# Gated sequence mixer followed by six windowed-attention transformer layers

A Trainium2 kernel in raw Bass, and a series of changes to it. Each change is traced through the code, then its result is given.

The first part works through `UNITS` = 8 units of 512 columns on PE, ACT and DVE, each engine running its own instruction stream and ordered only by semaphores. For each unit PE writes gate rows to `TP` and scores to `SCX` (the banks `SC[0]`, `SC[1]`, `QKV[0]`, `QKV[1]`), DVE and ACT turn them into weights in `gexp`, and `mixed_values` multiplies these with `st_v` into `OT`. DVE's `second_part` normalises the result, adds it to `xtok` and writes a layer-normalised copy to `st_x`, which PE transposes into `OT[0]` and ACT copies to `xT`. The semaphore `second_step` counts this chain with 26 increments per unit, while `first_step` counts the weights of the unit after it. Six transformer layers then run on `xT`, with projections, attention and feed-forward work pipelined over 32 tiles.

## The inputs

The reference program's inputs, by name, type and shape:

~~~text
x: float32 [64, 64, 128]
ctx_1024: float32 [64, 64, 128]
L0_xattn_igate_kernel: float32 [384, 4]
L0_xattn_igate_bias: float32 [4]
L0_xattn_fgate_kernel: float32 [384, 4]
L0_xattn_fgate_bias: float32 [4]
L0_xattn_outnorm_scale: float32 [128]
L0_ffn_Wqkv: float32 [6, 128, 3072]
L0_ffn_q_scale: float32 [6, 64]
L0_ffn_k_scale: float32 [6, 64]
L0_ffn_Wo: float32 [6, 1024, 128]
L0_ffn_ln_g: float32 [6, 128]
L0_ffn_ln_b: float32 [6, 128]
L0_ffn_W1: float32 [6, 128, 682]
L0_ffn_b1: float32 [6, 682]
L0_ffn_W2: float32 [6, 341, 128]
L0_ffn_b2: float32 [6, 128]
~~~

## The kernel

This version passes the check below. Parts that the changes do not touch are left out, as marked.

~~~python
from contextlib import ExitStack
import numpy as np
import concourse.bass as bass
from concourse import mybir
F32 = mybir.dt.float32
F32R = mybir.dt.float32r
BF16 = mybir.dt.bfloat16
I32 = mybir.dt.int32
ALU = mybir.AluOpType
ACT = mybir.ActivationFunctionType
AX_X = mybir.AxisListType.X
NSEQ, S, D = 64, 64, 128
NPAIR = NSEQ // 2
TOK = 2 * S
NTOK = NSEQ * S
NTILE = NPAIR
NQUAD = NTILE // 2
DEPTH, HEADS, DH = 6, 16, 64
INNER = HEADS * DH
XH = 4
XD = D // XH
FF = 341
FCH = [128, 128, FF - 256]
WINDOW = 32
NVEC = 9
MASKED = -1.0e30
MAGIC = float(0x5F3759DF)
WCOL = [0, INNER, 512, INNER + 512, 2 * INNER, 2 * INNER + 512]
UNITS = 8
LSTEPS, GSTEPS, ASTEPS, BSTEPS, BNORM = 8, 4, 6, 26, 16
SSTEPS = 14
def constants():
    half = np.arange(0, DH, 2, dtype=np.float64)
    inv_freq = 1.0 / 10000.0 ** (half / DH)
    t = np.arange(S, dtype=np.float64)
    freqs = np.concatenate([t[:, None] * inv_freq[None]] * 2, -1)
    base = (half + 0.4 * DH) / (1.4 * DH)
    scale = np.concatenate([base[None] ** ((t - S // 2) / (WINDOW // 2))[:, None]] * 2, -1)
    sign = np.where(np.arange(DH) < DH // 2, -1.0, 1.0)[None]
    rot = np.stack([8 * np.cos(freqs) * scale, 8 * sign * np.sin(freqs) * scale,
                    np.cos(freqs) / scale, sign * np.sin(freqs) / scale], 1)
    rot = np.tile(rot, (2, 1, 1)).astype(np.float32).reshape(TOK, 4 * DH)
    i, j = np.arange(S)[:, None], np.arange(S)[None]
    band = np.where((j <= i) & (j >= i - WINDOW), 0.0, MASKED).astype(np.float32)
    band = np.tile(band, (2, 8))
    causal = np.tile(np.where(i <= j, 0.0, MASKED).astype(np.float32), (2, 1))
    return rot, band, causal
def transformer_program(nc, x, ctx_in, wgate, bgate, outnorm, wqkv, qscale, kscale, wo, w1, w2, vec,
                        rot_c, band_c, causal_c, out):
    with ExitStack() as stack:
        def sb(name, shape, dt=F32):
            return stack.enter_context(nc.sbuf_tensor(name, shape, dt))
        def bank(name):
            return stack.enter_context(nc.psum_tensor(name, [128, 512], F32))
        def sem(name):
            return stack.enter_context(nc.semaphore(name))
        QKV = [bank("qkv0"), bank("qkv1")]
        TP = [bank("tp0"), bank("tp1")]
        SC = [bank("sc0"), bank("sc1")]
        OT = [bank("ot0"), bank("ot1")]
        SCX = [SC[0], SC[1], QKV[0], QKV[1]]
# ... lines 62 to 131 left out
        psm = sb("psm", [128, 12, 16])
        ld_x, ld_ctx, ld_small = sem("ld_x"), sem("ld_ctx"), sem("ld_small")
        ld_wqkv, ld_wo, ld_ffn = sem("ld_wqkv"), sem("ld_wo"), sem("ld_ffn")
        stored = sem("stored")
        const_made, const_init = sem("const_made"), sem("const_init")
        small_ready = sem("small_ready")
        norm_step, gate_step, scan_step, first_step, second_step = map(
            sem, ("norm_step", "gate_step", "scan_step", "first_step", "second_step"))
        ctx_staged, kept, scored, staged, mixed = map(sem, ("ctx_staged", "kept", "scored", "staged", "mixed"))
        qkv_mm, t_mm, s_mm, pt_mm, pv_mm, wo_mm = map(sem, ("qkv_mm", "t_mm", "s_mm", "pt_mm", "pv_mm", "wo_mm"))
        centre_mm, var_mm, w1_mm, w2_mm = map(sem, ("centre_mm", "var_mm", "w1_mm", "w2_mm"))
        qk_sq, qkv_evac, qkt_evac, e_exp, pt_evac, ot_evac = map(
            sem, ("qk_sq", "qkv_evac", "qkt_evac", "e_exp", "pt_evac", "ot_evac"))
        fsq_done, fln_done, frs_done, gelu_done, whi_done = map(
            sem, ("fsq_done", "fln_done", "frs_done", "gelu_done", "whi_done"))
        ss_red, newton, qn_ready, u_ready, s_max, s_sub, e_sum, e_inv = map(
            sem, ("ss_red", "newton", "qn_ready", "u_ready", "s_max", "s_sub", "e_sum", "e_inv"))
        resid, xs_half, xs_ready, fx_ready, fn_step, fxn_ready, h_ready, ffn_done = map(
            sem, ("resid", "xs_half", "xs_ready", "fx_ready", "fn_step", "fxn_ready", "h_ready", "ffn_done"))
# ... lines 151 to 153 left out
        ST = [psm[:, k, :] for k in range(12)]
        HALVES = (slice(0, 64), slice(64, 128))
        def bc(ap, n):
            return ap.unsqueeze(2).broadcast_to([ap.shape[0], ap.shape[1], n])
        def mid(ap, n):
            return ap.unsqueeze(1).broadcast_to([ap.shape[0], n, ap.shape[1]])
        def g3(ap, n):
            return ap.rearrange("p (a n) -> p a n", n=n)
        def views(k, width):
            cols = bass.ds(k * width, width) if not isinstance(k, int) else slice(k * width, k * width + width)
            return xT[0:64, cols], g3(xT[64:128, cols], S)[:, :, 0:S - 1]
        def late(t):
            return g3(t[64:128, :], S)[:, :, 1:S]
        block = stack.enter_context(nc.Block())
        @block.sync
        def _(sp):
            xv = x.rearrange("(p t) d -> t p d", t=TOK)
            cv = ctx_in.rearrange("(p t) d -> t p d", t=TOK)
            for k in range(2):
                sl = slice(k * 2048, (k + 1) * 2048)
                sp.dma_start(g3(xtok[:, sl], D), xv[:, k * 16:(k + 1) * 16, :]).then_inc(ld_x, 16)
                sp.dma_start(g3(ctok[:, sl], D), cv[:, k * 16:(k + 1) * 16, :]).then_inc(ld_ctx, 16)
            sp.dma_start(wg[:], wgate.rearrange("(k p) g -> p k g", p=128)).then_inc(ld_small, 16)
# ... lines 177 to 191 left out
            with sp.Fori(0, DEPTH - 1) as L:
                sp.wait_ge(whi_done, 6 * L + 6)
                sp.wait_ge(wlo_done, 6 * L + 6)
                sp.dma_start(w_raw[:], wqkv[bass.ds(L + 1, 1)].rearrange("o p n -> (o p) n")).then_inc(ld_wqkv, 16)
                sp.wait_ge(wo_mm, NTILE * L + NTILE)
                sp.dma_start(wo_s[:], wo[bass.ds(L + 1, 1)].rearrange("o p k n -> (o p) k n")).then_inc(ld_wo, 16)
                sp.wait_ge(w2_mm, NQUAD * L + NQUAD)
                sp.dma_start(w1_s[:], w1[bass.ds(L + 1, 1)].rearrange("o p n -> (o p) n")).then_inc(ld_ffn, 16)
# ... lines 200 to 206 left out
        def _(pool):
# ... lines 208 to 216 left out
            def rotate(n, i, first=False):
# ... lines 218 to 223 left out
                pool.wait_ge(u_ready, 4 * n + i + 1)
                gps.tensor_tensor(tr[:, i, :], tr[:, i, :], ur[:, i, :], ALU.add).then_inc(rot_ready, 1)
            def normalise(m, g):
                pool.wait_ge(e_inv, 2 * m + g + 1)
                gps.tensor_tensor(g3(es[:, g, :], S), g3(es[:, g, :], S), bc(sinv[:, g, :], S),
                                  ALU.mult).then_inc(pn_ready, 1)
            def step(n, a=True, b=True, first=False):
                if b:
                    normalise(n - 1, 0)
                if a:
                    rotate(n, 0, first)
                    rotate(n, 1, first)
                if b:
                    normalise(n - 1, 1)
                if a:
                    rotate(n, 2, first)
                    rotate(n, 3, first)
# ... lines 241 to 247 left out
        def _(pe):
            mm = nc.tensor.matmul
            def carry_wait(col=0):
                mm(OT[0][:, col:col + 1], identb[:], identb[:, 0:1], start=True, stop=True)
            def stage_transposes(u, first=False):
                pe.wait_ge(norm_step, LSTEPS * u + LSTEPS)
                pe.wait_ge(ctx_staged, u + 1)
                if not first:
                    pe.wait_ge(kept, u)
                for bk, src in zip(TP, (st_x, st_c)):
                    for k in range(4):
                        last = nc.tensor.transpose(bk[:, k * 128:(k + 1) * 128], src[:, k * 128:(k + 1) * 128], ident[:])
                last.then_inc(gate_step, 1)
            def gate_products(u):
                pe.wait_ge(gate_step, GSTEPS * u + 2)
                for k in range(4):
                    mm(SC[0][:, 8 * k:8 * k + 8], st_xT[:, k * 128:(k + 1) * 128], wg[:, 0, :], start=True, stop=False)
                    last = mm(SC[0][:, 8 * k:8 * k + 8], st_cT[:, k * 128:(k + 1) * 128], wg_kv[:], start=False, stop=True)
                last.then_inc(gate_step, 1)
            pe.wait_ge(const_made, 6)
            pe.wait_ge(small_ready, 1)
            stage_transposes(0, first=True)
            with pe.Fori(0, UNITS - 1) as u:
                gate_products(u)
                stage_transposes(u + 1)
            gate_products(UNITS - 1)
            pe.wait_ge(scan_step, 6)
            nc.tensor.transpose(TP[0][:, 0:128], gpk[:, 3, :], ident[:])
            nc.tensor.transpose(TP[0][:, 128:256], gpk[:, 0, :], ident[:]).then_inc(scan_step, 1)
            pe.wait_ge(scan_step, 12)
            nc.tensor.transpose(TP[1][:, 0:128], gro[:, 3, :], ident[:])
            nc.tensor.transpose(TP[1][:, 128:256], gro[:, 6, :], ident[:]).then_inc(scan_step, 1)
            def gate_rows_and_scores(u):
                pe.wait_ge(first_step, ASTEPS * u + 1)
                for k in range(4):
                    for h in range(XH):
                        for b in range(2):
                            c = k * XH + h
                            o = (k % 2) * 256 + h * 64
                            last = mm(TP[k // 2][HALVES[b], o:o + 64], st_sel[:, c:c + 1].broadcast_to([128, 64]),
                                      gro[:, 5, 64 * b:64 * b + 64], start=True, stop=True)
                last.then_inc(first_step, 1)
                for k in range(4):
                    for b in range(2):
                        for h in range(XH):
                            c = k * 128 + 64 * b
                            last = mm(SCX[h][HALVES[b], k * 64:k * 64 + 64], st_cT[32 * h:32 * h + 32, c:c + 64],
                                      st_xT[32 * h:32 * h + 32, c:c + 64], start=True, stop=True,
                                      tile_position=(32 * h, 64 * b))
                last.then_inc(scored, 1)
            def mixed_values(u):
                pe.wait_ge(first_step, ASTEPS * u + ASTEPS)
                pe.wait_ge(staged, u + 1)
                carry_wait()
                for k in range(4):
                    for h in range(XH):
                        for b in range(2):
                            c = k * XH + h
                            o = (k % 2) * 132 + h * 33
                            last = mm(OT[k // 2][HALVES[b], o:o + 33], gexp[HALVES[b], c * 64:(c + 1) * 64],
                                      st_v[HALVES[b], c, :], start=True, stop=True)
                last.then_inc(second_step, 1)
            def mixed_transposes(u):
                pe.wait_ge(second_step, BSTEPS * u + 24)
                for k in range(4):
                    last = nc.tensor.transpose(OT[0][:, k * 128:(k + 1) * 128], st_x[:, k * 128:(k + 1) * 128], ident[:])
                last.then_inc(second_step, 1)
            gate_rows_and_scores(0)
            with pe.Fori(0, UNITS - 1) as u:
                mixed_values(u)
                gate_rows_and_scores(u + 1)
                mixed_transposes(u)
            mixed_values(UNITS - 1)
            mixed_transposes(UNITS - 1)
            def project(n, par, i, first=False, layer=None):
                if layer is not None:
                    pe.wait_ge(whi_done, 6 * layer + i + 1)
                    pe.wait_ge(wlo_done, 6 * layer + i + 1)
                if not first or i >= 2:
                    pe.wait_ge(qkv_evac, 6 * n + i - 1)
                bk = QKV[i % 2]
                xh, xl = (t[:, par * 128:(par + 1) * 128] for t in (xs_hi, xs_lo))
                wh, wl = (t[:, WCOL[i]:WCOL[i] + 512] for t in (w_hi, w_lo))
                mm(bk[:], xh, wh, start=True, stop=False)
                mm(bk[:], xh, wl, start=False, stop=False)
                mm(bk[:], xl, wh, start=False, stop=True).then_inc(qkv_mm, 1)
            def transposes(m, i, first):
                if not first and i in (0, 3):
# ... lines 336 to 390 left out
            def ffn_centre(f, scored):
                pe.wait_ge(s_sub, scored)
                pe.wait_ge(fx_ready, f + 1)
                mm(SC[1][:, 0:256], centring[:], fx[:], start=True, stop=True).then_inc(centre_mm, 1)
            def ffn_var(f):
                pe.wait_ge(fsq_done, f + 1)
                mm(SC[1][:, 256:512], ones[:], fsq[:], start=True, stop=True).then_inc(var_mm, 1)
# ... lines 398 to 412 left out
            def step(n, par, L, a=True, b=True, c=True, up=None, down=None, first=False, b_first=False, c_first=False,
                     layer=None, ffn_layer=None):
                m, t = n - 1, n - 2
                if a:
                    pe.wait_ge(xs_ready, n + 1)
                    project(n, par, 0, first, layer)
                if c:
                    prob_transposes(t, 0)
                if a:
                    project(n, par, 1, first, layer)
                if b:
                    transposes(m, 0, b_first)
                if a:
                    project(n, par, 2, first, layer)
                if down is not None:
                    ffn_down(down, 2 * m - 1)
                if b:
                    transposes(m, 1, b_first)
                if a:
                    project(n, par, 3, first, layer)
                if c:
                    values(t, 0, par, c_first)
                if up is not None:
                    ffn_centre(up, 2 * m)
                if c:
                    prob_transposes(t, 1, b)
                if b:
                    scores(m, 0, b_first, down=down)
                if up is not None:
                    ffn_var(up)
                if b:
                    transposes(m, 2, b_first)
                if c:
                    values(t, 1, par, c_first)
                if b:
                    transposes(m, 3, b_first)
                if a:
                    project(n, par, 4, first, layer)
                if b:
                    scores(m, 1, b_first, up=up)
                if c:
                    out_product(t, L)
                if a:
                    project(n, par, 5, first, layer)
                if up is not None:
                    ffn_up(up, L if ffn_layer is None else ffn_layer, t)
# ... lines 459 to 492 left out
        def _(act):
            fn = nc.scalar.activation
            EPS = cst[:, 0:1]
            ONE = cst[:, 1:2]
            act.wait_ge(const_made, 6)
            act.wait_ge(ld_ctx, 32)
            def exp_ln_tables():
                nc.scalar.preload_act_table_set("natural_log_exp_and_others")
            exp_ln_tables()
            def ln_square(step, base):
                act.wait_ge(step, base + 3)
                fn(psq[:], st_x[:], ACT.Square).then_inc(step, 1)
            def ln_rstd(step, base):
                act.wait_ge(step, base + 5)
                fn(ST[2][:, 0:4], ST[2][:, 0:4], ACT.Ln, bias=EPS, scale=1.0 / D).then_inc(step, 1)
                act.wait_ge(step, base + 6)
                fn(ST[2][:, 0:4], ST[2][:, 0:4], ACT.Exp, scale=-0.5).then_inc(step, 1)
            def to_products(u):
                act.wait_ge(gate_step, GSTEPS * u + 1)
                nc.scalar.copy(st_xT[:], TP[0][:])
                nc.scalar.copy(st_cT[:], TP[1][:]).then_inc(gate_step, 1)
            def keep(u):
                nc.scalar.copy(xlT[:, bass.ds(u * 512, 512)], TP[0][:])
                nc.scalar.copy(xT[:, bass.ds(u * 512, 512)], TP[1][:]).then_inc(kept, 1)
            nc.scalar.copy(st_c[:], ctok[:, 0:512]).then_inc(ctx_staged, 1)
            ln_square(norm_step, 0)
            ln_rstd(norm_step, 0)
            with act.Fori(0, UNITS - 1) as u:
                to_products(u)
                ln_square(norm_step, LSTEPS * u + LSTEPS)
                nc.scalar.copy(st_c[:], ctok[:, bass.ds(u * 512 + 512, 512)]).then_inc(ctx_staged, 1)
                ln_rstd(norm_step, LSTEPS * u + LSTEPS)
                keep(u)
# ... lines 526 to 533 left out
            fn(em_tok[:], TP[1][:, 128:256], ACT.Exp).then_inc(scan_step, 1)
            def first_operands(u):
                act.wait_ge(first_step, ASTEPS * u)
                nc.scalar.copy(ST[7][:, 0:1], ident[:, 0:1])
                nc.scalar.copy(st_xT[:], xlT[:, bass.ds(u * 512, 512)])
                nc.scalar.copy(st_cT[:], xT[:, bass.ds(u * 512, 512)])
                nc.scalar.copy(st_a[:], a_tok[:, bass.ds(u * 16, 16)])
                nc.scalar.copy(st_sel[:], ident[:, bass.ds(u * 16, 16)]).then_inc(first_step, 1)
            def second_operands(u):
                nc.scalar.copy(st_v[:, :, 0:XD], g3(ctok[:, bass.ds(u * 512, 512)], XD))
                nc.scalar.copy(st_em[:], em_tok[:, bass.ds(u * 16, 16)]).then_inc(staged, 1)
            def weights_exp(u):
                act.wait_ge(first_step, ASTEPS * u + 4)
                fn(gexp[:], gexp[:], ACT.Exp).then_inc(first_step, 1)
            def second_part(u, meanwhile=None):
                base = BSTEPS * u
                act.wait_ge(second_step, base + 9)
                fn(psq[:], hmix[:], ACT.Square).then_inc(second_step, 1)
                if meanwhile is not None:
                    weights_exp(meanwhile)
                act.wait_ge(second_step, base + 11)
                fn(ST[5][:], ST[5][:], ACT.Ln, bias=EPS, scale=1.0 / XD).then_inc(second_step, 1)
                act.wait_ge(second_step, base + 12)
                fn(ST[5][:], ST[5][:], ACT.Exp, scale=-0.5).then_inc(second_step, 1)
                ln_square(second_step, base + BNORM)
                ln_rstd(second_step, base + BNORM)
                act.wait_ge(second_step, base + 25)
                nc.scalar.copy(ST[9][:, 0:1], ident[:, 0:1])
                nc.scalar.copy(xT[:, bass.ds(u * 512, 512)], OT[0][:]).then_inc(second_step, 1)
            act.wait_ge(scan_step, SSTEPS)
            nc.scalar.copy(st_xT[:], xlT[:, 0:512])
            nc.scalar.copy(st_cT[:], xT[:, 0:512])
            nc.scalar.copy(st_a[:], a_tok[:, 0:16])
            nc.scalar.copy(st_sel[:], ident[:, 0:16]).then_inc(first_step, 1)
            second_operands(0)
            weights_exp(0)
            with act.Fori(0, UNITS - 1) as u:
                first_operands(u + 1)
                second_part(u, meanwhile=u + 1)
                second_operands(u + 1)
            second_part(UNITS - 1)
            def split_hi(L, i, first=False):
                if i == 0:
                    act.wait_ge(ld_wqkv, 16 * L + 16)
                if not first:
                    act.wait_ge(qkv_mm, 6 * NTILE * L - 5 + i)
                sl = slice(WCOL[i], WCOL[i] + 512)
                nc.scalar.copy(w_hi[:, sl], w_raw[:, sl]).then_inc(whi_done, 1)
            def stationary_hi(n, par, local, early=False):
                if not early:
                    act.wait_ge(qkv_mm, 6 * n - 6)
                    act.wait_ge(xs_ready, n - 1)
                lo, hi = views(local, 128)
                half = slice(par * 128, par * 128 + 128)
                nc.scalar.copy(xs_hi[0:64, half], lo)
                nc.scalar.copy(late(xs_hi[:, half]), hi).then_inc(xs_half, 1)
            def ffn_input(f, q):
                act.wait_ge(resid, 2 * f + 2)
                lo, hi = views(q, 256)
                nc.scalar.copy(fx[0:64, :], lo)
                nc.scalar.copy(late(fx), hi).then_inc(fx_ready, 1)
            def square_qk(n, i, first):
                act.wait_ge(qkv_mm, 6 * n + i + 1)
                if not first or i >= 2:
                    act.wait_ge(ss_red, 4 * n + i - 1)
                fn(sq[:, i % 2, :], QKV[i % 2][:], ACT.Square).then_inc(qk_sq, 1)
            def evacuate_qk(n, i, first):
                if not first:
                    act.wait_ge(qn_ready, 4 * n + i - 3)
                nc.scalar.copy(raw[:, i, :], QKV[i % 2][:]).then_inc(qkv_evac, 1)
            def evacuate_v(n, i, par, early):
                act.wait_ge(qkv_mm, 6 * n + i + 1)
                if not early and i == 4:
                    act.wait_ge(pv_mm, 2 * n - 2)
                nc.scalar.copy(vt[:, par, (i - 4) * 512:(i - 3) * 512], QKV[i % 2][:]).then_inc(qkv_evac, 1)
            def evacuate_t(m, i, first):
                act.wait_ge(t_mm, 4 * m + i + 1)
                if not first:
                    act.wait_ge(s_mm, 2 * m - 1 + i // 2)
                dst = (qT, kT)[i % 2]
                nc.scalar.copy(dst[:, i // 2, :, :].rearrange("p k n -> p (k n)"), TP[i % 2][:]).then_inc(qkt_evac, 1)
            def exponent(m, g):
                act.wait_ge(s_sub, 2 * m + g + 1)
                fn(es[:, g, :], es[:, g, :], ACT.Exp).then_inc(e_exp, 1)
            def evacuate_pt(m, g, first):
                act.wait_ge(pt_mm, 2 * m + g + 1)
                if not first:
                    act.wait_ge(pv_mm, 2 * m - 1 + g)
                nc.scalar.copy(pT[:, g, :, :].rearrange("p k n -> p (k n)"), TP[g][:]).then_inc(pt_evac, 1)
            def evacuate_ot(m, first):
                act.wait_ge(pv_mm, 2 * m + 2)
# ... lines 625 to 629 left out
            def ffn_square(f):
                act.wait_ge(centre_mm, f + 1)
                fn(fsq[:], SC[1][:, 0:256], ACT.Square).then_inc(fsq_done, 1)
            def ffn_rstd(f):
                act.wait_ge(var_mm, f + 1)
                fn(fln[:], SC[1][:, 256:512], ACT.Ln, bias=EPS).then_inc(fln_done, 1)
                act.wait_ge(fln_done, f + 1)
                fn(frs[:], fln[:], ACT.Exp, scale=-0.5).then_inc(frs_done, 1)
            def ffn_gelu(f, L):
                act.wait_ge(vec_ready, L + 1)
                for c in range(3):
                    if c != 1:
                        act.wait_ge(w1_mm, 3 * f + 1 + c // 2)
                    src = OT[0][:, c * 256:(c + 1) * 256] if c < 2 else OT[1][0:FCH[2], 0:256]
                    fn(fh[0:FCH[c], c, :], src, ACT.Gelu, bias=vecs[0:FCH[c], 6 + c:7 + c]).then_inc(gelu_done, 1)
            def step(n, par, L, a=True, b=True, c=True, up=None, first=False, b_first=False, c_first=False,
                     early=False, split=None, nxt=None, up_q=None):
                m, t = n - 1, n - 2
                def hi(*chunks):
                    if split is not None:
                        for i in chunks:
                            split_hi(split, i, first)
                hi(0, 1)
                if a:
                    square_qk(n, 0, first)
                if c:
                    evacuate_pt(t, 0, c_first)
                hi(2)
                if a:
                    evacuate_qk(n, 0, first)
                    square_qk(n, 1, first)
                    evacuate_qk(n, 1, first)
                hi(3)
                if b:
                    evacuate_t(m, 0, b_first)
                if a:
                    square_qk(n, 2, first)
                if b:
                    evacuate_t(m, 1, b_first)
                if a:
                    square_qk(n, 3, first)
                if up is not None:
                    ffn_input(up, up_q)
                hi(4)
                if a:
                    evacuate_qk(n, 2, first)
                hi(5)
                if up is not None:
                    ffn_square(up)
                if c:
                    evacuate_pt(t, 1, c_first)
                if a:
                    evacuate_qk(n, 3, first)
                if nxt is not None:
                    stationary_hi(n + 1, 1 - par, nxt, early=first)
                if up is not None:
                    ffn_rstd(up)
                if par == 1:
                    exp_ln_tables()
                if b:
                    evacuate_t(m, 2, b_first)
                    exponent(m, 0)
                    evacuate_t(m, 3, b_first)
                if c:
                    evacuate_ot(t, c_first)
                if a:
                    evacuate_v(n, 4, par, early)
                    evacuate_v(n, 5, par, early)
                if b:
                    exponent(m, 1)
                if up is not None:
                    ffn_gelu(up, L)
            act.wait_ge(small_ready, 1)
            act.wait_ge(second_step, UNITS * BSTEPS)
            stationary_hi(0, 0, 0, early=True)
            step(0, 0, 0, b=False, c=False, first=True, early=True, split=0, nxt=1)
            step(1, 1, 0, c=False, b_first=True, early=True, nxt=2)
            step(2, 0, 0, c_first=True, nxt=3)
            step(3, 1, 0, nxt=4)
            with act.Fori(2, NQUAD) as q:
                step(2 * q, 0, 0, up=q - 2, up_q=q - 2, nxt=2 * q + 1)
                step(2 * q + 1, 1, 0, nxt=(2 * q + 2) % NTILE)
            with act.Fori(1, DEPTH) as L:
# ... lines 713 to 729 left out
        def _(dve):
# ... lines 731 to 735 left out
            v.memset(gro[:, 7, :], 0.0).then_inc(const_made, 1)
            dve.wait_ge(ld_small, 16 * 13)
            dve.wait_ge(const_made, 6)
            v.tensor_copy(band[:], band_f[:])
            v.tensor_copy(identb[:], ident[:])
            tt(centring[:], ident[:], ones[:], ALU.subtract)
            v.tensor_copy(vecs[:], vecs_all[:, 0:NVEC]).then_inc(vec_ready, 1)
            tt(tabs[:], rot_base[:], scales[:, 0, :, :].rearrange("p a b -> p (a b)"), ALU.mult).then_inc(tabs_ready, 1)
            tt(wg_kv[:], wg[:, 1, :], wg[:, 2, :], ALU.add).then_inc(small_ready, 1)
            def ln_sums(step, base, xs, free=None, between=None):
                if base is not None:
                    dve.wait_ge(step, base)
                    v.memset(ST[8][:, 0:1], 0.0)
                else:
                    base = 0
                v.tensor_reduce(ST[0][:, 0:4], g3(xs, D), AX_X, ALU.add).then_inc(step, 1)
                dve.wait_ge(step, base + 1)
                ts(ST[1][:, 0:4], ST[0][:, 0:4], 1.0 / D, None, ALU.mult).then_inc(step, 1)
                dve.wait_ge(step, base + 2)
                if free is not None:
                    dve.wait_ge(gate_step, free)
                    v.memset(ST[8][:, 0:1], 0.0)
                tt(g3(st_x[:], D), g3(xs, D), bc(ST[1][:, 0:4], D), ALU.subtract).then_inc(step, 1)
                if between is not None:
                    between()
                dve.wait_ge(step, base + 4)
                v.tensor_reduce(ST[2][:, 0:4], g3(psq[:], D), AX_X, ALU.add).then_inc(step, 1)
            def ln_scale(step, base):
                dve.wait_ge(step, base + 7)
                tt(g3(st_x[:], D), g3(st_x[:], D), bc(ST[2][:, 0:4], D), ALU.mult).then_inc(step, 1)
            def keep_gates(u):
                dve.wait_ge(gate_step, GSTEPS * u + 3)
                ts(gtok[:, bass.ds(u * 4, 4), :], g3(SC[0][:, 0:32], 8), 1.0, None, ALU.mult).then_inc(gate_step, 1)
            dve.wait_ge(ld_x, 32)
            ln_sums(norm_step, None, xtok[:, 0:512])
            ln_scale(norm_step, 0)
            with dve.Fori(0, UNITS - 1) as u:
                ln_sums(norm_step, LSTEPS * u + LSTEPS, xtok[:, bass.ds(u * 512 + 512, 512)], free=GSTEPS * u + 1)
                ln_scale(norm_step, LSTEPS * u + LSTEPS)
                keep_gates(u)
            keep_gates(UNITS - 1)
            dve.wait_ge(gate_step, UNITS * GSTEPS)
            tt(g3(gpk[:, 0, :], XH), gtok[:, :, 0:4], mid(bg[:, 0:4], NPAIR), ALU.add)
            tt(g3(gpk[:, 1, :], XH), gtok[:, :, 4:8], mid(bg[:, 4:8], NPAIR), ALU.add).then_inc(scan_step, 1)
            dve.wait_ge(scan_step, 1)
            ts(gpk[:, 2, :], gpk[:, 1, :], -1.0, None, ALU.mult).then_inc(scan_step, 1)
            dve.wait_ge(scan_step, 2)
            tt(gpk[:, 2, :], gpk[:, 2, :], gpk[:, 1, :], ALU.min).then_inc(scan_step, 1)
            dve.wait_ge(scan_step, 5)
            stt(gpk[:, 3, :], gpk[:, 1, :], 0.0, gpk[:, 2, :], ALU.min, ALU.subtract).then_inc(scan_step, 1)
# ... lines 786 to 791 left out
            dve.wait_ge(scan_step, 9)
            tt(gro[:, 3, :], gro[:, 1, :], gro[:, 2, :], ALU.subtract).then_inc(scan_step, 1)
            dve.wait_ge(scan_step, 10)
            for sl in HALVES:
# ... lines 796 to 800 left out
            def log_weights(u):
                base = ASTEPS * u
                dve.wait_ge(first_step, base + 2)
                for k in range(2):
                    last = tt(g3(gexp[:, k * 512:(k + 1) * 512], S), g3(TP[k][:], S), bc(st_a[:, k * 8:(k + 1) * 8], S), ALU.add)
                last.then_inc(first_step, 1)
                dve.wait_ge(first_step, base + 3)
                stt(g3(gexp[:], S), g3(gexp[:], S), 0.0, mid(causal[:], 16), ALU.min, ALU.add).then_inc(first_step, 1)
            def weighted_scores(u):
                dve.wait_ge(first_step, ASTEPS * u + 5)
                dve.wait_ge(scored, u + 1)
                for h in range(XH):
                    e = gexp[:].rearrange("p (k h s) -> p k h s", k=4, h=XH)[:, :, h, :]
                    last = stt(e, g3(SCX[h][:, 0:256], S), float(XD) ** -0.5, e, ALU.mult, ALU.mult)
                last.then_inc(first_step, 1)
            def second_part(u, following=None):
                base = BSTEPS * u
                dve.wait_ge(second_step, base + 1)
                for k in range(2):
                    last = ts(ST[3][:, k * 8:(k + 1) * 8], g3(OT[k][:, 0:264], 33)[:, :, 32], -1.0, None, ALU.mult)
                last.then_inc(second_step, 1)
                dve.wait_ge(second_step, base + 2)
                for k in range(2):
                    last = tt(ST[3][:, k * 8:(k + 1) * 8], g3(OT[k][:, 0:264], 33)[:, :, 32], ST[3][:, k * 8:(k + 1) * 8], ALU.max)
                last.then_inc(second_step, 1)
                dve.wait_ge(second_step, base + 3)
                tt(ST[3], ST[3], st_em[:], ALU.max).then_inc(second_step, 1)
                dve.wait_ge(second_step, base + 4)
                ts(ST[3], ST[3], 1e-6, None, ALU.add).then_inc(second_step, 1)
                dve.wait_ge(second_step, base + 5)
                v.reciprocal(ST[3], ST[3]).then_inc(second_step, 1)
                dve.wait_ge(second_step, base + 6)
                for k in range(2):
                    last = tt(g3(hmix[:, k * 256:(k + 1) * 256], XD), g3(OT[k][:, 0:264], 33)[:, :, 0:32],
                              bc(ST[3][:, k * 8:(k + 1) * 8], XD), ALU.mult)
                last.then_inc(second_step, 1)
                dve.wait_ge(second_step, base + 7)
                v.tensor_reduce(ST[4], g3(hmix[:], XD), AX_X, ALU.add).then_inc(second_step, 1)
                dve.wait_ge(second_step, base + 8)
                ts(ST[4], ST[4], 1.0 / XD, None, ALU.mult).then_inc(mixed, 1)
                dve.wait_ge(mixed, u + 1)
                tt(g3(hmix[:], XD), g3(hmix[:], XD), bc(ST[4], XD), ALU.subtract).then_inc(second_step, 1)
                if following is not None:
                    log_weights(following)
                dve.wait_ge(second_step, base + 10)
                v.tensor_reduce(ST[5], g3(psq[:], XD), AX_X, ALU.add).then_inc(second_step, 1)
                dve.wait_ge(second_step, base + 13)
                tt(g3(hmix[:], XD), g3(hmix[:], XD), bc(ST[5], XD), ALU.mult).then_inc(second_step, 1)
                dve.wait_ge(second_step, base + 14)
                tt(g3(hmix[:], D), g3(hmix[:], D), mid(onorm[:], 4), ALU.mult).then_inc(second_step, 1)
                x1 = xtok[:, bass.ds(u * 512, 512)]
                dve.wait_ge(second_step, base + 15)
                tt(x1, x1, hmix[:], ALU.add).then_inc(second_step, 1)
                ln_sums(second_step, base + BNORM, x1,
                        between=None if following is None else lambda: weighted_scores(following))
                ln_scale(second_step, base + BNORM)
            log_weights(0)
            weighted_scores(0)
            with dve.Fori(0, UNITS - 1) as u:
                second_part(u, following=u + 1)
            second_part(UNITS - 1)
            def split_lo(L, *chunks):
                for i in chunks:
                    dve.wait_ge(whi_done, 6 * L + i + 1)
                    sl = slice(WCOL[i], WCOL[i] + 512)
                    tt(w_lo[:, sl], w_raw[:, sl], w_hi[:, sl].bitcast(F32), ALU.subtract).then_inc(wlo_done, 1)
            def stationary_lo(n, par, local):
                dve.wait_ge(xs_half, n + 1)
                lo, hi = views(local, 128)
                half = slice(par * 128, par * 128 + 128)
                tt(xs_lo[0:64, half], lo, xs_hi[0:64, half].bitcast(F32), ALU.subtract)
                tt(late(xs_lo[:, half]), hi, late(xs_hi[:, half].bitcast(F32)), ALU.subtract).then_inc(xs_ready, 1)
            def sum_squares(n, i, first):
                dve.wait_ge(qk_sq, 4 * n + i + 1)
                if i == 0 and not first:
                    dve.wait_ge(newton, 12 * n)
                v.tensor_reduce(ss[:, 8 * i:8 * i + 8], g3(sq[:, i % 2, :], DH), AX_X, ALU.add).then_inc(ss_red, 1)
            def norm_op(n, k, first):
                y, a, b = nwt[:, 0, :], nwt[:, 1, :], nwt[:, 2, :]
# ... lines 880 to 895 left out
            def unit_qk(n, i, first):
# ... lines 897 to 899 left out
                if i == 0 and not first:
                    dve.wait_ge(t_done, 4 * n)
                tt(g3(qn[:, i, :], DH), g3(raw[:, i, :], DH), bc(rinv[:, 8 * i:8 * i + 8], DH), ALU.mult).then_inc(qn_ready, 1)
            def sine_qk(n, i, first):
                dve.wait_ge(qn_ready, 4 * n + i + 1)
                if i == 0 and not first:
                    dve.wait_ge(rot_ready, 4 * n)
                o = (2 * (i % 2) + 1) * DH
                swapped = qn[:, i, :].rearrange("p (h t d) -> p h t d", t=2, d=32)[:, :, ::-1, :]
                tab = tabs[:, o:o + DH].rearrange("p (t d) -> p t d", t=2).unsqueeze(1).broadcast_to([128, 8, 2, 32])
                tt(ur[:, i, :].rearrange("p (h t d) -> p h t d", t=2, d=32), swapped, tab, ALU.mult).then_inc(u_ready, 1)
            def row_max(m, g):
                dve.wait_ge(s_mm, 2 * m + g + 1)
                v.tensor_reduce(smax[:, g, :], g3(SC[g][:], S), AX_X, ALU.max).then_inc(s_max, 1)
            def row_shift(m, g, first):
                dve.wait_ge(s_max, 2 * m + g + 1)
                if not first:
                    dve.wait_ge(pt_mm, 2 * m + g - 1)
                tt(g3(es[:, g, :], S), g3(SC[g][:], S), bc(smax[:, g, :], S), ALU.subtract).then_inc(s_sub, 1)
            def row_sum(m, g):
                dve.wait_ge(e_exp, 2 * m + g + 1)
                v.tensor_reduce(ssum[:, g, :], g3(es[:, g, :], S), AX_X, ALU.add).then_inc(e_sum, 1)
            def row_inverse(m, g, first):
                dve.wait_ge(e_sum, 2 * m + g + 1)
                if not first:
                    dve.wait_ge(pn_ready, 2 * m + g - 1)
                v.reciprocal(sinv[:, g, :], ssum[:, g, :]).then_inc(e_inv, 1)
            def residual(w, local):
                dve.wait_ge(wo_mm, w + 1)
                cols = bass.ds(local * 128, 128) if not isinstance(local, int) else slice(local * 128, local * 128 + 128)
                tt(xT[:, cols], OT[0][:, 0:128], xT[:, cols], ALU.add).then_inc(resid, 1)
            def ffn_scale(f):
                dve.wait_ge(frs_done, f + 1)
                tt(fxn[:], SC[1][:, 0:256], frs[:], ALU.mult).then_inc(fn_step, 1)
            def ffn_gain(f):
                dve.wait_ge(fn_step, f + 1)
                ts(fxn[:], fxn[:], vecs[:, 0:1], vecs[:, 1:2], ALU.mult, ALU.add).then_inc(fxn_ready, 1)
# ... lines 937 to 944 left out
            def ffn_residual(f, q):
                dve.wait_ge(w2_mm, f + 1)
                cols = bass.ds(q * 256, 256) if not isinstance(q, int) else slice(q * 256, q * 256 + 256)
                stt(xT[:, cols], SC[0][:, 0:256], vecs[:, 2:3], xT[:, cols], ALU.add, ALU.add).then_inc(ffn_done, 1)
# ... lines 949 to 956 left out
                def norm_ops(*ops):
                    if a:
                        for k in ops:
                            norm_op(n, k, first)
# ... lines 961 to 1015 left out
                if b:
                    row_sum(m, 1)
                if a:
                    unit_qk(n, 3, first)
                if b:
                    row_inverse(m, 1, b_first)
                if a:
                    sine_qk(n, 2, first)
                    sine_qk(n, 3, first)
            dve.wait_ge(second_step, UNITS * BSTEPS)
            dve.wait_ge(tabs_ready, 1)
            stationary_lo(0, 0, 0)
            step(0, 0, b=False, first=True, tables=0, nxt=1)
            step(1, 1, b_first=True, nxt=2)
            step(2, 0, w=0, nxt=3)
            step(3, 1, w=1, nxt=4)
            with dve.Fori(2, NQUAD) as q:
                step(2 * q, 0, w=2 * q - 2, up=q - 2, nxt=2 * q + 1)
                step(2 * q + 1, 1, w=2 * q - 1, down=q - 2, down_q=q - 2, nxt=(2 * q + 2) % NTILE)
            with dve.Fori(1, DEPTH) as L:
# ... lines 1036 to 1040 left out
                dve.wait_ge(ffn_done, g)
                ts(vecs[:], vecs_all[:, bass.ds(L * NVEC, NVEC)], 1.0, None, ALU.mult).then_inc(vec_ready, 1)
                with dve.Fori(2, NQUAD) as q:
                    n, g = NTILE * L + 2 * q, NQUAD * L + q
# ... lines 1045 to 1053 left out
            for k in range(UNITS):
                dve.wait_ge(end_mm, k + 1)
                sl = slice(k * 512, (k + 1) * 512)
                tt(xtok[:, sl], QKV[k % 2][:], xtok[:, sl], ALU.add).then_inc(end_add, 1)
_ARRAYS = ["x", "ctx", "wgate", "bgate", "outnorm", "wqkv", "qscale", "kscale", "wo", "w1", "w2", "vec", "rot", "band", "causal"]
def kernel(**inputs):
# ... lines 1060 to 1085 left out
    for name in _ARRAYS:
        arr = _np.ascontiguousarray(a[name])
        arrays[f"in_{name}"] = arr
        args.append(nc.dram_tensor(f"in_{name}", arr.shape, _mybir.dt.from_np(arr.dtype), kind="ExternalInput").ap())
    args.append(nc.dram_tensor("out_x", (NTOK, D), _mybir.dt.float32, kind="ExternalOutput").ap())
# ... lines 1091 to 1094 left out
~~~

## The check

Each version is built for the chip and then run in the instruction-level simulator with its race detector on. The run must end, and the outputs must be finite and agree with the reference within bounds. A version can fail by a data race (a PSUM bank conflict among them), a semaphore race, a deadlock, NaN or inf, wrong values, a read of memory that it has not written, or a refusal by the build. The simulator fills memory that was never written with NaN and refuses most reads of bytes that still belong to an earlier tile.

## Change 1, to the kernel above

~~~diff
--- before.py
+++ after.py
@@ -823,20 +823,20 @@
                 for k in range(2):
                     last = tt(ST[3][:, k * 8:(k + 1) * 8], g3(OT[k][:, 0:264], 33)[:, :, 32], ST[3][:, k * 8:(k + 1) * 8], ALU.max)
                 last.then_inc(second_step, 1)
+                dve.wait_ge(second_step, base + 2)
+                tt(ST[3], ST[3], st_em[:], ALU.max).then_inc(second_step, 1)
                 dve.wait_ge(second_step, base + 3)
-                tt(ST[3], ST[3], st_em[:], ALU.max).then_inc(second_step, 1)
+                ts(ST[3], ST[3], 1e-6, None, ALU.add).then_inc(second_step, 1)
                 dve.wait_ge(second_step, base + 4)
-                ts(ST[3], ST[3], 1e-6, None, ALU.add).then_inc(second_step, 1)
+                v.reciprocal(ST[3], ST[3]).then_inc(second_step, 1)
                 dve.wait_ge(second_step, base + 5)
-                v.reciprocal(ST[3], ST[3]).then_inc(second_step, 1)
-                dve.wait_ge(second_step, base + 6)
                 for k in range(2):
                     last = tt(g3(hmix[:, k * 256:(k + 1) * 256], XD), g3(OT[k][:, 0:264], 33)[:, :, 0:32],
                               bc(ST[3][:, k * 8:(k + 1) * 8], XD), ALU.mult)
                 last.then_inc(second_step, 1)
+                dve.wait_ge(second_step, base + 6)
+                v.tensor_reduce(ST[4], g3(hmix[:], XD), AX_X, ALU.add).then_inc(second_step, 1)
                 dve.wait_ge(second_step, base + 7)
-                v.tensor_reduce(ST[4], g3(hmix[:], XD), AX_X, ALU.add).then_inc(second_step, 1)
-                dve.wait_ge(second_step, base + 8)
                 ts(ST[4], ST[4], 1.0 / XD, None, ALU.mult).then_inc(mixed, 1)
                 dve.wait_ge(mixed, u + 1)
                 tt(g3(hmix[:], XD), g3(hmix[:], XD), bc(ST[4], XD), ALU.subtract).then_inc(second_step, 1)
~~~

The change lowers by one the `second_step` threshold of each DVE wait in `second_part` from the `st_em` maximum to the scaling of `ST[4]`, leaving instructions and increments in place. Two things are to be checked: whether each lowered wait still covers completion of the instruction that wrote the `ST[3]`, `hmix` or `ST[4]` values read next, and whether the later `second_step` thresholds in ACT and DVE still match the increments.

PE's `mixed_values` takes `second_step` to base + 1, the two negations into `ST[3]` take it to base + 2, and the two maxima, the second of which carries the increment, take it to base + 3. The `st_em` maximum reads all 16 columns of `ST[3]`, 8 written by each maximum. It now stands behind `dve.wait_ge(second_step, base + 2)`, the threshold that the maxima themselves waited for, so the wait is met before either has finished.

The Trainium skill, page "VectorE: DVE Perf Modes", states that the drain between two DVE instructions does not make a read after a write safe and that AWS's compiler asks for a semaphore there. The read of `ST[3]` therefore races, beginning with the half that the first maximum writes. The five lowered waits behind it are each one short in the same way, but this read is issued first.

The later thresholds still match: no increment moved, the subtraction still makes base + 9 for ACT, and `mixed` is unchanged. They all lie behind the unordered read.

Verdict: it fails with a data race.

Result: the version failed with a data race.

~~~text
RaceCondition: Single-core race (core 0)
READ(psm) without proper synchronization with prior op WRITE(psm) which is DVE instruction #95, but this READ is only synchronized with DVE instructions through #94.
Prior Instruction I-4635 : DVE TensorTensor wait:S[second_step]>=R[DVE_tmp_4632] out=[dt.float32@psm_set+48:[[192, 128], [1, 8]]] in=[dt.float32@ot0_set+32:[[512, 128], [33, 8]], dt.float32@psm_set+48:[[192, 128], [1, 8]]] op=AluOpType.max 
Current Instruction I-4638 : DVE TensorTensor wait:S[second_step]>=R[DVE_tmp_4632] out=[dt.float32@psm_set+48:[[192, 128], [1, 16]]] in=[dt.float32@psm_set+48:[[192, 128], [1, 16]], dt.float32@st_em_set:[[16, 128], [1, 16]]] op=AluOpType.max  update:S[second_step]++1
~~~

## Change 2, to the kernel above

~~~diff
--- before.py
+++ after.py
@@ -27,7 +27,7 @@
 MAGIC = float(0x5F3759DF)
 WCOL = [0, INNER, 512, INNER + 512, 2 * INNER, 2 * INNER + 512]
 UNITS = 8
-LSTEPS, GSTEPS, ASTEPS, BSTEPS, BNORM = 8, 4, 6, 26, 16
+LSTEPS, GSTEPS, ASTEPS, BSTEPS, BNORM = 8, 4, 6, 24, 16
 SSTEPS = 14
 def constants():
     half = np.arange(0, DH, 2, dtype=np.float64)
@@ -138,6 +138,7 @@
         norm_step, gate_step, scan_step, first_step, second_step = map(
             sem, ("norm_step", "gate_step", "scan_step", "first_step", "second_step"))
         ctx_staged, kept, scored, staged, mixed = map(sem, ("ctx_staged", "kept", "scored", "staged", "mixed"))
+        x1_mm, x1_kept = sem("x1_mm"), sem("x1_kept")
         qkv_mm, t_mm, s_mm, pt_mm, pv_mm, wo_mm = map(sem, ("qkv_mm", "t_mm", "s_mm", "pt_mm", "pv_mm", "wo_mm"))
         centre_mm, var_mm, w1_mm, w2_mm = map(sem, ("centre_mm", "var_mm", "w1_mm", "w2_mm"))
         qk_sq, qkv_evac, qkt_evac, e_exp, pt_evac, ot_evac = map(
@@ -277,7 +278,7 @@
             pe.wait_ge(scan_step, 12)
             nc.tensor.transpose(TP[1][:, 0:128], gro[:, 3, :], ident[:])
             nc.tensor.transpose(TP[1][:, 128:256], gro[:, 6, :], ident[:]).then_inc(scan_step, 1)
-            def gate_rows_and_scores(u):
+            def gate_rows_and_scores(u, first=False):
                 pe.wait_ge(first_step, ASTEPS * u + 1)
                 for k in range(4):
                     for h in range(XH):
@@ -557,9 +558,10 @@
                 fn(ST[5][:], ST[5][:], ACT.Exp, scale=-0.5).then_inc(second_step, 1)
                 ln_square(second_step, base + BNORM)
                 ln_rstd(second_step, base + BNORM)
-                act.wait_ge(second_step, base + 25)
+            def keep_x1(u):
+                act.wait_ge(x1_mm, u + 1)
                 nc.scalar.copy(ST[9][:, 0:1], ident[:, 0:1])
-                nc.scalar.copy(xT[:, bass.ds(u * 512, 512)], OT[0][:]).then_inc(second_step, 1)
+                nc.scalar.copy(xT[:, bass.ds(u * 512, 512)], QKV[0][:]).then_inc(x1_kept, 1)
             act.wait_ge(scan_step, SSTEPS)
             nc.scalar.copy(st_xT[:], xlT[:, 0:512])
             nc.scalar.copy(st_cT[:], xT[:, 0:512])
@@ -567,11 +569,17 @@
             nc.scalar.copy(st_sel[:], ident[:, 0:16]).then_inc(first_step, 1)
             second_operands(0)
             weights_exp(0)
-            with act.Fori(0, UNITS - 1) as u:
+            first_operands(1)
+            second_part(0, meanwhile=1)
+            second_operands(1)
+            with act.Fori(1, UNITS - 1) as u:
                 first_operands(u + 1)
+                keep_x1(u - 1)
                 second_part(u, meanwhile=u + 1)
                 second_operands(u + 1)
+            keep_x1(UNITS - 2)
             second_part(UNITS - 1)
+            keep_x1(UNITS - 1)
             def split_hi(L, i, first=False):
                 if i == 0:
                     act.wait_ge(ld_wqkv, 16 * L + 16)
@@ -700,7 +708,7 @@
                 if up is not None:
                     ffn_gelu(up, L)
             act.wait_ge(small_ready, 1)
-            act.wait_ge(second_step, UNITS * BSTEPS)
+            act.wait_ge(x1_kept, UNITS)
             stationary_hi(0, 0, 0, early=True)
             step(0, 0, 0, b=False, c=False, first=True, early=True, split=0, nxt=1)
             step(1, 1, 0, c=False, b_first=True, early=True, nxt=2)
@@ -742,7 +750,7 @@
             v.tensor_copy(vecs[:], vecs_all[:, 0:NVEC]).then_inc(vec_ready, 1)
             tt(tabs[:], rot_base[:], scales[:, 0, :, :].rearrange("p a b -> p (a b)"), ALU.mult).then_inc(tabs_ready, 1)
             tt(wg_kv[:], wg[:, 1, :], wg[:, 2, :], ALU.add).then_inc(small_ready, 1)
-            def ln_sums(step, base, xs, free=None, between=None):
+            def ln_sums(step, base, xs, free=None):
                 if base is not None:
                     dve.wait_ge(step, base)
                     v.memset(ST[8][:, 0:1], 0.0)
@@ -753,11 +761,9 @@
                 ts(ST[1][:, 0:4], ST[0][:, 0:4], 1.0 / D, None, ALU.mult).then_inc(step, 1)
                 dve.wait_ge(step, base + 2)
                 if free is not None:
-                    dve.wait_ge(gate_step, free)
+                    dve.wait_ge(*free)
                     v.memset(ST[8][:, 0:1], 0.0)
                 tt(g3(st_x[:], D), g3(xs, D), bc(ST[1][:, 0:4], D), ALU.subtract).then_inc(step, 1)
-                if between is not None:
-                    between()
                 dve.wait_ge(step, base + 4)
                 v.tensor_reduce(ST[2][:, 0:4], g3(psq[:], D), AX_X, ALU.add).then_inc(step, 1)
             def ln_scale(step, base):
@@ -770,7 +776,7 @@
             ln_sums(norm_step, None, xtok[:, 0:512])
             ln_scale(norm_step, 0)
             with dve.Fori(0, UNITS - 1) as u:
-                ln_sums(norm_step, LSTEPS * u + LSTEPS, xtok[:, bass.ds(u * 512 + 512, 512)], free=GSTEPS * u + 1)
+                ln_sums(norm_step, LSTEPS * u + LSTEPS, xtok[:, bass.ds(u * 512 + 512, 512)], free=(gate_step, GSTEPS * u + 1))
                 ln_scale(norm_step, LSTEPS * u + LSTEPS)
                 keep_gates(u)
             keep_gates(UNITS - 1)
@@ -813,7 +819,7 @@
                     e = gexp[:].rearrange("p (k h s) -> p k h s", k=4, h=XH)[:, :, h, :]
                     last = stt(e, g3(SCX[h][:, 0:256], S), float(XD) ** -0.5, e, ALU.mult, ALU.mult)
                 last.then_inc(first_step, 1)
-            def second_part(u, following=None):
+            def second_part(u, following=None, first=False):
                 base = BSTEPS * u
                 dve.wait_ge(second_step, base + 1)
                 for k in range(2):
@@ -851,12 +857,14 @@
                 x1 = xtok[:, bass.ds(u * 512, 512)]
                 dve.wait_ge(second_step, base + 15)
                 tt(x1, x1, hmix[:], ALU.add).then_inc(second_step, 1)
-                ln_sums(second_step, base + BNORM, x1,
-                        between=None if following is None else lambda: weighted_scores(following))
+                if following is not None:
+                    weighted_scores(following)
+                ln_sums(second_step, base + BNORM, x1, free=None if first else (x1_mm, u))
                 ln_scale(second_step, base + BNORM)
             log_weights(0)
             weighted_scores(0)
-            with dve.Fori(0, UNITS - 1) as u:
+            second_part(0, following=1, first=True)
+            with dve.Fori(1, UNITS - 1) as u:
                 second_part(u, following=u + 1)
             second_part(UNITS - 1)
             def split_lo(L, *chunks):
@@ -1022,7 +1030,7 @@
                 if a:
                     sine_qk(n, 2, first)
                     sine_qk(n, 3, first)
-            dve.wait_ge(second_step, UNITS * BSTEPS)
+            dve.wait_ge(x1_kept, UNITS)
             dve.wait_ge(tabs_ready, 1)
             stationary_lo(0, 0, 0)
             step(0, 0, b=False, first=True, tables=0, nxt=1)
~~~

The change sets `BSTEPS` to 24, moves ACT's copy of the transposed x1 into `keep_x1`, which reads `QKV[0]` under `x1_mm`, and runs `weighted_scores` before `ln_sums`. Two things are to be checked: whether PE writes the transposes to `QKV[0]` and increments `x1_mm` once per unit, and whether `second_step` receives exactly `BSTEPS` increments per unit from PE, ACT and DVE together.

`mixed_transposes` is untouched: it waits for `BSTEPS * u + 24`, writes `OT[0]` and ends in `last.then_inc(second_step, 1)`. The diff uses its new `x1_mm` only in waits, so `keep_x1(0)` blocks ACT for good. That is a second fault, but ACT meets it only after `second_operands(1)` has made `staged` 2, and PE and DVE can go on.

Per unit `second_step` receives 2 increments from PE, 6 from ACT and 17 from DVE, which is 25 against a `BSTEPS` of 24. In unit 0 `mixed_transposes(0)` waits for 24 and makes the 25th. DVE opens unit 1 with `dve.wait_ge(second_step, base + 1)`, also 25, so the transposes meet the wait meant for `mixed_values(1)`.

PE's next matmul is the `carry_wait()` of `mixed_values(1)`. It writes a column of `OT[0]` while DVE reads other columns of that bank for `ST[3]`, and nothing orders the two. The Trainium skill, page "PSUM — Partial Sum Buffer", states that two engines in one bank and quadrant collide even on disjoint columns.

Verdict: it fails with a data race.

Result: the version failed with a data race.

~~~text
PsumBankConflict: PSUM bank conflict (core 0): DVE READ(ot0) and the earlier PE WRITE(ot0) both use PSUM bank 6, partitions 0-31, and nothing orders them: the earlier instruction is PE instruction #298 and engine DVE is only synchronized with PE instructions through #297. Two engines may not access one 2048-byte PSUM bank within the same 32-partition quadrant at the same time, reads included and whether or not their bytes overlap (here partitions 0-127 on PE and 0-127 on DVE): the bank is one single-ported RAM per partition and the hardware does not arbitrate. On trn2 the NEFF runs to completion and NRT reports TRAINIUM_NC_ERROR_TYPE_PSUM_COLLISION (NRT_EXEC_COMPLETED_WITH_ERR, code 1004), a colliding read can return corrupted data and a colliding Activation or DVE write is mostly dropped; measured for every pairing of a PE write, an Activation read or write and a DVE read or write in one block, clean across quadrants and across banks. Order the two with a semaphore wait, or put them on different banks. (neuron-cc's scheduler fences such pairs, in a pass concourse does not run; Tile serializes the accesses to each PSUM bank.)
[cut]
~~~

## Change 3, to the kernel above

This one passes the check and is taken as given; a later change starts from it.

~~~diff
--- before.py
+++ after.py
@@ -138,6 +138,7 @@
         norm_step, gate_step, scan_step, first_step, second_step = map(
             sem, ("norm_step", "gate_step", "scan_step", "first_step", "second_step"))
         ctx_staged, kept, scored, staged, mixed = map(sem, ("ctx_staged", "kept", "scored", "staged", "mixed"))
+        x1_mm, x1_kept = sem("x1_mm"), sem("x1_kept")
         qkv_mm, t_mm, s_mm, pt_mm, pv_mm, wo_mm = map(sem, ("qkv_mm", "t_mm", "s_mm", "pt_mm", "pv_mm", "wo_mm"))
         centre_mm, var_mm, w1_mm, w2_mm = map(sem, ("centre_mm", "var_mm", "w1_mm", "w2_mm"))
         qk_sq, qkv_evac, qkt_evac, e_exp, pt_evac, ot_evac = map(
@@ -277,7 +278,7 @@
             pe.wait_ge(scan_step, 12)
             nc.tensor.transpose(TP[1][:, 0:128], gro[:, 3, :], ident[:])
             nc.tensor.transpose(TP[1][:, 128:256], gro[:, 6, :], ident[:]).then_inc(scan_step, 1)
-            def gate_rows_and_scores(u):
+            def gate_rows_and_scores(u, first=False):
                 pe.wait_ge(first_step, ASTEPS * u + 1)
                 for k in range(4):
                     for h in range(XH):
~~~

## Change 4, on top of change 3

This one passes the check and is taken as given; later changes start from it.

~~~diff
--- before.py
+++ after.py
@@ -27,7 +27,7 @@
 MAGIC = float(0x5F3759DF)
 WCOL = [0, INNER, 512, INNER + 512, 2 * INNER, 2 * INNER + 512]
 UNITS = 8
-LSTEPS, GSTEPS, ASTEPS, BSTEPS, BNORM = 8, 4, 6, 26, 16
+LSTEPS, GSTEPS, ASTEPS, BSTEPS, BNORM = 8, 4, 6, 24, 16
 SSTEPS = 14
 def constants():
     half = np.arange(0, DH, 2, dtype=np.float64)
@@ -288,6 +288,8 @@
                             last = mm(TP[k // 2][HALVES[b], o:o + 64], st_sel[:, c:c + 1].broadcast_to([128, 64]),
                                       gro[:, 5, 64 * b:64 * b + 64], start=True, stop=True)
                 last.then_inc(first_step, 1)
+                if not first:
+                    pe.wait_ge(x1_kept, u - 1)
                 for k in range(4):
                     for b in range(2):
                         for h in range(XH):
@@ -308,18 +310,23 @@
                             last = mm(OT[k // 2][HALVES[b], o:o + 33], gexp[HALVES[b], c * 64:(c + 1) * 64],
                                       st_v[HALVES[b], c, :], start=True, stop=True)
                 last.then_inc(second_step, 1)
-            def mixed_transposes(u):
-                pe.wait_ge(second_step, BSTEPS * u + 24)
+            def mixed_transposes(u, last_unit=False):
+                pe.wait_ge(second_step, BSTEPS * u + BSTEPS + (0 if last_unit else 1))
+                if last_unit:
+                    pe.wait_ge(x1_kept, u)
                 for k in range(4):
-                    last = nc.tensor.transpose(OT[0][:, k * 128:(k + 1) * 128], st_x[:, k * 128:(k + 1) * 128], ident[:])
-                last.then_inc(second_step, 1)
-            gate_rows_and_scores(0)
-            with pe.Fori(0, UNITS - 1) as u:
+                    last = nc.tensor.transpose(QKV[0][:, k * 128:(k + 1) * 128], st_x[:, k * 128:(k + 1) * 128], ident[:])
+                last.then_inc(x1_mm, 1)
+            gate_rows_and_scores(0, first=True)
+            mixed_values(0)
+            gate_rows_and_scores(1, first=True)
+            with pe.Fori(1, UNITS - 1) as u:
                 mixed_values(u)
+                mixed_transposes(u - 1)
                 gate_rows_and_scores(u + 1)
-                mixed_transposes(u)
             mixed_values(UNITS - 1)
-            mixed_transposes(UNITS - 1)
+            mixed_transposes(UNITS - 2)
+            mixed_transposes(UNITS - 1, last_unit=True)
             def project(n, par, i, first=False, layer=None):
                 if layer is not None:
                     pe.wait_ge(whi_done, 6 * layer + i + 1)
@@ -558,9 +565,10 @@
                 fn(ST[5][:], ST[5][:], ACT.Exp, scale=-0.5).then_inc(second_step, 1)
                 ln_square(second_step, base + BNORM)
                 ln_rstd(second_step, base + BNORM)
-                act.wait_ge(second_step, base + 25)
+            def keep_x1(u):
+                act.wait_ge(x1_mm, u + 1)
                 nc.scalar.copy(ST[9][:, 0:1], ident[:, 0:1])
-                nc.scalar.copy(xT[:, bass.ds(u * 512, 512)], OT[0][:]).then_inc(second_step, 1)
+                nc.scalar.copy(xT[:, bass.ds(u * 512, 512)], QKV[0][:]).then_inc(x1_kept, 1)
             act.wait_ge(scan_step, SSTEPS)
             nc.scalar.copy(st_xT[:], xlT[:, 0:512])
             nc.scalar.copy(st_cT[:], xT[:, 0:512])
@@ -568,11 +576,17 @@
             nc.scalar.copy(st_sel[:], ident[:, 0:16]).then_inc(first_step, 1)
             second_operands(0)
             weights_exp(0)
-            with act.Fori(0, UNITS - 1) as u:
+            first_operands(1)
+            second_part(0, meanwhile=1)
+            second_operands(1)
+            with act.Fori(1, UNITS - 1) as u:
                 first_operands(u + 1)
+                keep_x1(u - 1)
                 second_part(u, meanwhile=u + 1)
                 second_operands(u + 1)
+            keep_x1(UNITS - 2)
             second_part(UNITS - 1)
+            keep_x1(UNITS - 1)
             def split_hi(L, i, first=False):
                 if i == 0:
                     act.wait_ge(ld_wqkv, 16 * L + 16)
@@ -701,7 +715,7 @@
                 if up is not None:
                     ffn_gelu(up, L)
             act.wait_ge(small_ready, 1)
-            act.wait_ge(second_step, UNITS * BSTEPS)
+            act.wait_ge(x1_kept, UNITS)
             stationary_hi(0, 0, 0, early=True)
             step(0, 0, 0, b=False, c=False, first=True, early=True, split=0, nxt=1)
             step(1, 1, 0, c=False, b_first=True, early=True, nxt=2)
@@ -754,7 +768,7 @@
                 ts(ST[1][:, 0:4], ST[0][:, 0:4], 1.0 / D, None, ALU.mult).then_inc(step, 1)
                 dve.wait_ge(step, base + 2)
                 if free is not None:
-                    dve.wait_ge(gate_step, free)
+                    dve.wait_ge(*free)
                     v.memset(ST[8][:, 0:1], 0.0)
                 tt(g3(st_x[:], D), g3(xs, D), bc(ST[1][:, 0:4], D), ALU.subtract).then_inc(step, 1)
                 if between is not None:
@@ -771,7 +785,7 @@
             ln_sums(norm_step, None, xtok[:, 0:512])
             ln_scale(norm_step, 0)
             with dve.Fori(0, UNITS - 1) as u:
-                ln_sums(norm_step, LSTEPS * u + LSTEPS, xtok[:, bass.ds(u * 512 + 512, 512)], free=GSTEPS * u + 1)
+                ln_sums(norm_step, LSTEPS * u + LSTEPS, xtok[:, bass.ds(u * 512 + 512, 512)], free=(gate_step, GSTEPS * u + 1))
                 ln_scale(norm_step, LSTEPS * u + LSTEPS)
                 keep_gates(u)
             keep_gates(UNITS - 1)
@@ -814,7 +828,7 @@
                     e = gexp[:].rearrange("p (k h s) -> p k h s", k=4, h=XH)[:, :, h, :]
                     last = stt(e, g3(SCX[h][:, 0:256], S), float(XD) ** -0.5, e, ALU.mult, ALU.mult)
                 last.then_inc(first_step, 1)
-            def second_part(u, following=None):
+            def second_part(u, following=None, first=False):
                 base = BSTEPS * u
                 dve.wait_ge(second_step, base + 1)
                 for k in range(2):
@@ -852,7 +866,7 @@
                 x1 = xtok[:, bass.ds(u * 512, 512)]
                 dve.wait_ge(second_step, base + 15)
                 tt(x1, x1, hmix[:], ALU.add).then_inc(second_step, 1)
-                ln_sums(second_step, base + BNORM, x1,
+                ln_sums(second_step, base + BNORM, x1, free=None if first else (x1_mm, u),
                         between=None if following is None else lambda: weighted_scores(following))
                 ln_scale(second_step, base + BNORM)
             log_weights(0)
~~~

## Change 5, on top of change 4

~~~diff
--- before.py
+++ after.py
@@ -563,6 +563,8 @@
                 fn(ST[5][:], ST[5][:], ACT.Ln, bias=EPS, scale=1.0 / XD).then_inc(second_step, 1)
                 act.wait_ge(second_step, base + 12)
                 fn(ST[5][:], ST[5][:], ACT.Exp, scale=-0.5).then_inc(second_step, 1)
+                if meanwhile is not None:
+                    second_operands(meanwhile)
                 ln_square(second_step, base + BNORM)
                 ln_rstd(second_step, base + BNORM)
             def keep_x1(u):
@@ -578,12 +580,10 @@
             weights_exp(0)
             first_operands(1)
             second_part(0, meanwhile=1)
-            second_operands(1)
             with act.Fori(1, UNITS - 1) as u:
                 first_operands(u + 1)
                 keep_x1(u - 1)
                 second_part(u, meanwhile=u + 1)
-                second_operands(u + 1)
             keep_x1(UNITS - 2)
             second_part(UNITS - 1)
             keep_x1(UNITS - 1)
@@ -757,7 +757,7 @@
             v.tensor_copy(vecs[:], vecs_all[:, 0:NVEC]).then_inc(vec_ready, 1)
             tt(tabs[:], rot_base[:], scales[:, 0, :, :].rearrange("p a b -> p (a b)"), ALU.mult).then_inc(tabs_ready, 1)
             tt(wg_kv[:], wg[:, 1, :], wg[:, 2, :], ALU.add).then_inc(small_ready, 1)
-            def ln_sums(step, base, xs, free=None, between=None):
+            def ln_sums(step, base, xs, free=None):
                 if base is not None:
                     dve.wait_ge(step, base)
                     v.memset(ST[8][:, 0:1], 0.0)
@@ -771,8 +771,6 @@
                     dve.wait_ge(*free)
                     v.memset(ST[8][:, 0:1], 0.0)
                 tt(g3(st_x[:], D), g3(xs, D), bc(ST[1][:, 0:4], D), ALU.subtract).then_inc(step, 1)
-                if between is not None:
-                    between()
                 dve.wait_ge(step, base + 4)
                 v.tensor_reduce(ST[2][:, 0:4], g3(psq[:], D), AX_X, ALU.add).then_inc(step, 1)
             def ln_scale(step, base):
@@ -866,12 +864,14 @@
                 x1 = xtok[:, bass.ds(u * 512, 512)]
                 dve.wait_ge(second_step, base + 15)
                 tt(x1, x1, hmix[:], ALU.add).then_inc(second_step, 1)
-                ln_sums(second_step, base + BNORM, x1, free=None if first else (x1_mm, u),
-                        between=None if following is None else lambda: weighted_scores(following))
+                if following is not None:
+                    weighted_scores(following)
+                ln_sums(second_step, base + BNORM, x1, free=None if first else (x1_mm, u))
                 ln_scale(second_step, base + BNORM)
             log_weights(0)
             weighted_scores(0)
-            with dve.Fori(0, UNITS - 1) as u:
+            second_part(0, following=1, first=True)
+            with dve.Fori(1, UNITS - 1) as u:
                 second_part(u, following=u + 1)
             second_part(UNITS - 1)
             def split_lo(L, *chunks):
@@ -1037,7 +1037,7 @@
                 if a:
                     sine_qk(n, 2, first)
                     sine_qk(n, 3, first)
-            dve.wait_ge(second_step, UNITS * BSTEPS)
+            dve.wait_ge(x1_kept, UNITS)
             dve.wait_ge(tabs_ready, 1)
             stationary_lo(0, 0, 0)
             step(0, 0, b=False, first=True, tables=0, nxt=1)
~~~

The change moves `second_operands` ahead of `ln_square` and `weighted_scores` ahead of `ln_sums`, peels DVE's first unit, and starts DVE's layer part on `x1_kept`. Two things are to be checked: whether the next unit's `mixed_values` cannot increment `second_step` while the current unit still waits on its normalisation counts, and whether `st_v` and `st_em` are rewritten only after the current unit's last reads.

In unit 0 the x1 addition makes increment 16 of `second_step`. The first `tensor_reduce` of `ln_sums` writes `ST[0]` and makes 17, and the scaling into `ST[1]` waits for 17 at `dve.wait_ge(step, base + 1)`. `mixed_values(1)` on PE waits only for `first_step` 12 and `staged` 2. `second_operands(1)` now makes `staged` 2 directly behind the `Exp` that makes increment 13, and `weighted_scores(1)` makes `first_step` 12 between the x1 addition and `ln_sums`.

From there nothing holds PE back until DVE's normalisation is through. Its increment is free to be the one from 16 to 17, so the wait for 17 has two updates that can meet it. If PE's arrives first, DVE reads `ST[0]` while the reduce is still writing it. The waits for 18 to 23 are exposed too, and 17 is the first.

`st_v` is last read by `mixed_values(0)`, increment 1, and `st_em` by DVE at increment 4. ACT rewrites both behind `act.wait_ge(second_step, base + 12)`, so that place holds, but it does not order PE's increment.

Verdict: it fails with a semaphore race.

Result: the version failed with a semaphore race.

~~~text
SemaphoreRace: PE (I-589) increments semaphore 114:second_step from 21 to 22 and is not ordered after DVE (I-4798)'s wait for it >= 17, which can be met by DVE (I-4796) (incremented it to 17) and also by this update: on hardware the wait may pass after either.
~~~
